# A change to a kernel

A Trainium2 kernel in raw Bass. Each change is traced through the code before it is run; then its result is given, and at the end why.

## The inputs

From the reference program:

~~~python
kernel_name = 'mk_gnn_resnorm_d2_gnn_r64_11d99d'
~~~

The reference program's inputs, by name, type and shape:

~~~text
x: float32 [50000, 256]
src: int32 [25000]
dst: int32 [25000]
edge_weight: float32 [25000]
node_vec: float32 [50000]
L0_gnn_W_mean: float32 [256, 256]
L0_gnn_b_mean: float32 [256]
L0_gnn_W_ego: float32 [256, 128]
L0_gnn_b_ego: float32 [128]
L0_gnn_W_nb: float32 [256, 128]
L0_gnn_b_nb: float32 [128]
L0_gnn_gate_weight: float32 []
L0_gnn_gate_bias: float32 []
L1_gnn_W1: float32 [4, 256, 256]
L1_gnn_b1: float32 [4, 256]
L1_gnn_W2: float32 [4, 256, 64]
L1_gnn_b2: float32 [4, 64]
L1_gnn_A1: float32 [4, 129, 129]
L1_gnn_ab1: float32 [4, 129]
L1_gnn_A2: float32 [4, 129, 1]
L1_gnn_ab2: float32 [4, 1]
~~~

## The kernel

This version passes the check below. Parts that the changes do not touch are left out, as marked.

~~~python
import numpy as np
import concourse.bass as bass
from concourse import mybir
from contextlib import ExitStack
F32, F32R, F16 = mybir.dt.float32, mybir.dt.float32r, mybir.dt.float16
BF16, I32 = mybir.dt.bfloat16, mybir.dt.int32
ALU, ACT = mybir.AluOpType, mybir.ActivationFunctionType
AX = mybir.AxisListType
P, D = 128, 256
HEADS, HID, FEAT = 4, 256, 64
ATT = 2 * FEAT + 1
EPS = 1e-5
HALF = 5
CHUNK = 4
class Steps:
    def __init__(self, eng, sem):
        self.eng, self.sem, self.base, self.n = eng, sem, 0, 0
    def done(self, ins):
        ins.then_inc(self.sem, 1)
        self.n += 1
    def wait(self, back=0):
        self.eng.wait_ge(self.sem, self.base + (self.n - back))
    def loop(self, n, body):
        first = self.base + self.n
        body(0)
        per = self.base + self.n - first
        if n > 1:
            with self.eng.Fori(1, n) as j:
                self.base, self.n = j * per + first, 0
                body(j)
                assert self.n == per
        self.base, self.n = first + n * per, 0
# ... lines 33 to 63 left out
def after(t, k):
    return not isinstance(t, int) or t >= k
def row1(ap):
    return ap.unsqueeze(0)
def build(nc, x, src, dst, edge_weight, node_vec, W_mean, b_mean, W_ego, b_ego, W_nb, b_nb, gate_weight,
          gate_bias, W1, b1, W2, b2, A1, ab1, A2, ab2, out):
    N, E = x.shape[0], src.shape[0]
    NT = N // P
    ITER = NT // (2 * HALF)
    assert ITER * 2 * HALF == NT
    EC, ER = E // P, E % P
    ET = EC + 1
# ... lines 76 to 78 left out
    with ExitStack() as ctx:
        def sb(n, s, d=F32):
            return ctx.enter_context(nc.sbuf_tensor(n, s, d))
        def sem(n):
            return ctx.enter_context(nc.semaphore(n))
        part = [ExitStack()]
        def tmp(n, s, d=F32):
            return part[0].enter_context(nc.sbuf_tensor(n, s, d))
        def give_back():
# ... lines 88 to 94 stand in the diff
        rec_mid = nc.dram_tensor("rec_mid", [P * ET, 4], F32).ap()
        edge_tab = nc.dram_tensor("edge_tab", [ET, P, 2 * D], F32).ap()
        DIG = 256
        ident = sb("ident", [P, P])
# ... lines 99 to 105 stand in the diff
        bias3 = sb("bias3", [3, NB], BF16)
        gwb = sb("gwb", [P, 2])
        w_node = sb("w_node", [P, 2, 384])
        w_nb = sb("w_nb", [P, 2, 384])
# ... lines 110 to 119 left out
        rec = sb("rec", [P, ET, 4])
        tmp_i = sb("tmp_i", [P, 2, ET], I32)
# ... lines 122 to 126 left out
        pad_neg = sb("pad_neg", [P, ET])
# ... lines 128 to 140 stand in the diff
        ones16 = sb("ones16", [P, P], F16)
# ... lines 142 to 149 stand in the diff
        in_sem = sem("inputs_loaded")
# ... lines 151 to 155 left out
        s_bias = sem("bias_parts")
# ... lines 157 to 163 stand in the diff
        pool_hop, dve_hop = sem("pool_hop"), sem("dve_hop")
        pc = [0]
        with nc.Block() as block:
            @block.sync
            def _(sp):
                n = [0]
                def load(dst_, src_):
                    sp.dma_start(dst_, src_).then_inc(in_sem, 16)
                    n[0] += 1
                sp.wait_ge(const_ready, 1)
# ... lines 174 to 207 left out
                sp.wait_ge(s_bias, 1)
                for k in range(3):
                    sp.dma_start(bias3[k:k + 1, :], bias_part[:, k, :]).then_inc(s_bias3, 16)
                sp.wait_ge(s_bias3, 48)
            loaded = pc[0]
            @block.gpsimd
            def _(pool):
# ... lines 215 to 220 left out
                hop.wait()
# ... lines 222 to 231 left out
                hop.wait()
# ... lines 233 to 236 left out
                hop.wait()
                pool.sem_inc(const_ready, 1)
            @block.scalar
# ... lines 240 to 252 stand in the diff
                v = nc.vector
                st = Steps(dve, dve1)
# ... lines 255 to 264 left out
                st.done(v.tensor_single_scalar(tmp_i[:, 1, :], tmp_i[:, 0, :], DIG - 1, ALU.bitwise_and))
                st.wait()
# ... lines 267 to 280 stand in the diff
                st.done(v.tensor_tensor(rest_down[:, :], rest16[:, :], ident[:, :], ALU.subtract))
                st.wait()
                st.done(v.scalar_tensor_tensor(out=rest_down[:, :], in0=ident[:, :], scalar=-float(BASE),
# ... lines 284 to 297 left out
                v.tensor_copy(bias_part[:, 2, :], bias_row[:, :]).then_inc(s_bias, 1)
# ... lines 299 to 305 stand in the diff
        stats = tmp("stats", [P, TEN, 6])
# ... lines 307 to 310 left out
        nb_s = tmp("nb_s", [P, TEN])
        x_in = [sem(f"x_in{s}") for s in range(2)]
        h_out = [sem(f"h_out{s}") for s in range(2)]
        o_out = [sem(f"o_out{s}") for s in range(2)]
        xt_ready, xt_copied, p_ready = sem("xt_ready"), sem("xt_copied"), sem("p_ready")
        a_done, h_done, s_done = sem("a_done"), sem("h_done"), sem("s_done")
        mv_done, var_ready, sd_ready, r_done, nb_ready, o_done = (sem(n) for n in (
            "mv_done", "var_ready", "sd_ready", "r_done", "nb_ready", "o_done"))
        x_main = x[0:P * NT].rearrange("(p t) d -> p t d", p=P)
        c_main = hc_tab[0:P * NT].rearrange("(p t) two d -> p t two d", p=P)
        h_main = hc_tab[0:P * NT].rearrange("(p t) two d -> p t two d", p=P)
# ... lines 322 to 328 stand in the diff
        first_at = tmp("first_at", [P, 2 * DIG])
# ... lines 330 to 332 left out
        sel_i = tmp("sel_i", [P, SR, 2, CHUNK], I32)
        idx1 = tmp("idx1", [P, SR, CHUNK], I32)
        rec_slot = tmp("rec_slot", [P, SR, CHUNK, 4])
# ... lines 336 to 342 stand in the diff
        slot_full = sem("slot_full")
        rec_out = [sem(f"rec_out{b}") for b in range(SR)]
        rec_in = sem("rec_in")
        CHUNKS_IN = [len(range(b, NCH, SR)) for b in range(SR)]
# ... lines 347 to 353 stand in the diff
        all_one = tmp("all_one", [P, ET])
        row_a = tmp("row_a", [P, ET])
        row_b = tmp("row_b", [P, ET])
        own_row = tmp("own_row", [P, 1])
# ... lines 358 to 380 stand in the diff
            return j - begin // TEN + w // TEN, w % TEN
# ... lines 382 to 400 left out
        with nc.Block() as block:
            @block.sync
            def _(sp):
                def load(j, s):
                    if later(j):
                        sp.wait_ge(a_done, j * TEN + (s + 1) * HALF - TEN)
                    sp.dma_start(X[s][:, :, :], x_main[:, bass.ds(j * TEN + s * HALF, HALF), :])\
# ... lines 408 to 422 stand in the diff
                    elif s == 0:
# ... lines 424 to 440 stand in the diff
                for s in range(2):
                    store_o(ITER - 2, s)
                    half(ITER - 1, s, False)
                for s in range(2):
                    store_o(ITER - 1, s)
                for s in range(2):
# ... lines 447 to 453 stand in the diff
                sp.wait_ge(o_out[0], 16 * ITER + 16)
            @block.gpsimd
            def _(pool):
# ... lines 457 to 479 stand in the diff
                            pool.wait_ge(rec_out[b], (n + k * CHUNKS_IN[b]) * 64)
                        pool.sem_inc(pool_hop, 1)
                        g.tensor_copy(rec_slot[:, b, :, :], source[:, bass.ds(c * CHUNK, CHUNK), :])\
                            .then_inc(slot_full, 1)
                    def place(c, b, n):
# ... lines 485 to 487 left out
                        for q in range(CHUNK):
                            g.indirect_dma_start(out=table,
                                                 out_offset=bass.IndirectOffsetOnAxis(idx1[:, b, q:q + 1], 0),
                                                 in_=rec_slot[:, b, q, :], in_offset=None).then_inc(rec_out[b], 16)
# ... lines 492 to 495 left out
                g.dma_start(rec2[:, :, :], rec_mid.rearrange("(p t) f -> p t f", p=P)).then_inc(rec_in, 16)
                pool.wait_ge(rec_in, 16)
                sort_pass(1, rec2, rec_tab)
                flat = rec_tab.rearrange("(p t) f -> p t f", p=P)
                g.dma_start(rec[:, :, :], flat).then_inc(rec_in, 16)
                with nc.allow_non_contiguous_dma(reason="one key for each partition"):
                    g.dma_start(edge_key[0:P - 1, 0:1], flat[1:P, 0, 0:1]).then_inc(rec_in, 16)
                    g.dma_start(edge_key[1:P, 1:2], flat[0:P - 1, ET - 1, 0:1]).then_inc(rec_in, 16)
                pool.wait_ge(c_zeroed, 16 * (NT // ZT + 2))
                pool.wait_ge(tab_ready, 1)
                def index(t, q, n):
                    if q % RS:
                        return
                    many = min(RS, ET - t) if isinstance(t, int) else RS
                    if after(t, 2 * RS):
                        for r in range(RS):
                            pool.wait_ge(cn_out[r], (n * 2 + q // RS - 1) * 16)
                    pool.sem_inc(pool_hop, 1)
                    g.tensor_copy(e_idx[:, q:q + many, :], idx_s[:, bass.ds(t, many), :]).then_inc(i_full, many)
                def fetch(t, q, n):
                    pool.wait_ge(i_full, t + 1)
                    if after(t, RS):
                        pool.wait_ge(acc_ready, t - (RS - 1))
                    pool.sem_inc(pool_hop, 1)
                    g.indirect_dma_start(out=xg[q % RS][:, :], out_offset=None, in_=x,
                                         in_offset=bass.IndirectOffsetOnAxis(e_idx[:, q, 0:1], 0))\
                        .then_inc(xg_in[q % RS], 16)
                def put(t, q, n):
                    pool.wait_ge(cn_ready, t + 1)
                    pool.sem_inc(pool_hop, 1)
                    g.indirect_dma_start(out=hc_halves, out_offset=bass.IndirectOffsetOnAxis(e_idx[:, q, 2:3], 0),
                                         in_=cn[q % RS][:, :], in_offset=None, bounds_check=last_half, oob_is_err=False)\
                        .then_inc(cn_out[q % RS], 16)
# ... lines 529 to 538 stand in the diff
            def _(act):
                a = nc.scalar
                def copy_x(t, i):
# ... lines 542 to 544 left out
                    a.activation(xT[i % XR][:, :], bank[0][:, 0:D], ACT.Copy).then_inc(xt_copied, 1)
# ... lines 546 to 557 left out
                def norm(t, half, i):
                    s, k = i // HALF, i % HALF
# ... lines 560 to 584 stand in the diff
                    if not isinstance(t, int) or 1 <= t <= ET:
                        main_part(t - 1, (k - 1) % RS, r * 2 + (k - 1) // RS)
                def side(j, i, part):
                    now = j * TEN + i if isinstance(j, int) else None
                    for k, begin in enumerate((SORT1, SORT2)):
                        if part == 1 + k or now is not None and begin <= now < begin + PAIRS:
                            select(k, *pairs(j, i, begin))
                    if part == 3 or now is not None and SUMS < now:
# ... lines 593 to 600 stand in the diff
                    if now == FIX + 3:
                        act.wait_ge(turned, ET + 1)
                        a.activation(accT[0][:, :], bank[5][:, 0:D], ACT.Copy).then_inc(turned_out, 1)
# ... lines 604 to 629 left out
            def _(dve):
                v = nc.vector
                st = Steps(dve, dve3)
                def first(t, i):
                    s, k = i // HALF, i % HALF
                    dve.wait_ge(p_ready, t + 1)
                    if after(t, TEN):
# ... lines 637 to 655 stand in the diff
                    for k in range(n):
                        ins = v.bn_aggr(mv[:, s * HALF + k, :], stats[:, s * HALF + k, :])
                    ins.then_inc(mv_done, 1)
# ... lines 659 to 668 left out
                def count_tile(t, q):
                    if after(t, 8):
                        dve.wait_ge(oh_used, t - 7)
                    for d in range(2):
                        ins = v.tensor_scalar(oh[:, q, d * DIG:(d + 1) * DIG], iota_d[:, :],
                                              dig[:, d, bass.ds(t, 1)], None, ALU.is_equal)
                    ins.then_inc(oh_ready, 1)
# ... lines 676 to 687 left out
                def second_digits():
                    dve.wait_ge(rec_in, 16)
# ... lines 690 to 732 left out
                def sort_step(k, begin, j, i, part):
                    now = j * TEN + i if isinstance(j, int) else None
# ... lines 735 to 747 left out
                key = rec[:, :, 0]
                def tables():
                    dve.wait_ge(rec_in, 64)
                    st.done(v.memset(all_one[:, :], 1.0))
# ... lines 752 to 758 stand in the diff
                    st.done(v.tensor_tensor(ends[:, ET - 1:ET], rec[:, ET - 1, 0:1], edge_key[:, 0:1], ALU.not_equal))
# ... lines 760 to 766 stand in the diff
                                            ALU.mult))
# ... lines 768 to 793 left out
                    st.done(v.tensor_tensor(idx_s[:, :, 3], key, ends[:, :], ALU.add))
# ... lines 795 to 810 stand in the diff
                    st.done(v.scalar_tensor_tensor(out=earlier_same[:, :], in0=bank[5][:, 0:P],
# ... lines 812 to 818 stand in the diff
                    dve.wait_ge(carry_out, 1)
                    st.done(v.tensor_copy(deg_all[:, 0:1], bank[4][:, D:D + 1]))
# ... lines 821 to 825 left out
                    st.done(v.reciprocal(deg_all[:, 1:2], deg_all[:, 0:1]))
# ... lines 827 to 841 stand in the diff
                        dve.wait_ge(turned, t - (RS - 1))
                    if after(t, 1):
                        dve.wait_ge(acc_ready, t)
# ... lines 845 to 860 stand in the diff
                        for t, k, r in tiles24(j, i, CNT):
                            if not isinstance(t, int) or t < ET:
# ... lines 863 to 871 left out
                    if now == TABLES + 1:
# ... lines 873 to 882 stand in the diff
                        first(j * TEN + i, i)
# ... lines 884 to 907 left out
            def _(pe):
                t_ = nc.tensor
                def turn(t, i, jx):
# ... lines 911 to 917 left out
                    ins.then_inc(xt_ready, 1)
                def product(t, i):
# ... lines 920 to 927 left out
                    ins.then_inc(p_ready, 1)
                def count_tile(t, q):
                    pe.wait_ge(oh_ready, t + 1)
                    t_.matmul(bank[5][:, :], ones16[:, :], oh[:, q, :], start=isinstance(t, int) and t == 0,
                              stop=isinstance(t, int) and t == ET - 1, skip_group_check=True).then_inc(oh_used, 1)
# ... lines 933 to 941 left out
                def rest(k, s, w):
# ... lines 943 to 953 left out
                def sort_step(k, s, w, r):
                    if isinstance(s, int) and s == 0:
                        start_places(k)
                    else:
                        rest(k, s - 1, w - 1)
# ... lines 959 to 975 stand in the diff
                    if not isinstance(t, int) or t < ET:
                        turn_sum(t, k % RS)
                    if not isinstance(t, int) or 1 <= t <= ET:
                        product_sum(t - 1, (k - 1) % RS)
# ... lines 980 to 985 left out
                def turn_carry():
                    pe.wait_ge(carry_out, 1)
                    for c in range(2):
                        ins = t_.transpose(bank[5][:, c * P:(c + 1) * P], carry[:, c * P:(c + 1) * P], ident[:, :])
# ... lines 990 to 996 stand in the diff
                    ins.then_inc(prod_ready, 1)
                def side(j, i, part):
                    now = j * TEN + i if isinstance(j, int) else None
# ... lines 1000 to 1006 left out
                    if part == 3 or now is not None and SUMS < now:
                        for t, k, r in tiles24(j, i, SUMS, 1):
# ... lines 1009 to 1014 stand in the diff
                        {1: carries, 2: turn_carry, 4: product_carry}[now - FIX]()
# ... lines 1016 to 1025 left out
                product(NT, 0)
# ... lines 1027 to 1033 stand in the diff
        u_mv = [tmp(f"u_mv{s}", [P, 4, 2]) for s in range(2)]
# ... lines 1035 to 1047 left out
        base_ready = sem("base_ready")
# ... lines 1049 to 1055 stand in the diff
         cat_ready, f_turned, f_ready, a_ready, at_read, dots_done, sc_done, el_full) = (sem(n) for n in names)
        x_out = [sem(f"x_out{s}") for s in range(2)]
        f_out = [sem(f"f_out{s}") for s in range(2)]
        with nc.Block() as block:
            @block.gpsimd
            def _(pool):
                g = nc.gpsimd
                def fetch(u, s):
                    if after(u, 2):
                        pool.wait_ge(u_in[s], (u - s) * 32)
                        pool.wait_ge(u_sum, u - 1)
                    pool.sem_inc(pool_hop, 1)
                    g.tensor_copy(u_idx[:, s, :, :], idx_s[:, bass.ds(u * 2, 2), :]).then_inc(u_full, 1)
                    pool.wait_ge(u_full, u + 1)
                    pool.sem_inc(pool_hop, 1)
                    for b in range(2):
                        g.indirect_dma_start(out=u_hc[s][:, b, :], out_offset=None, in_=hc_rows,
                                             in_offset=bass.IndirectOffsetOnAxis(u_idx[:, s, b, 1:2], 0))\
                            .then_inc(u_in[s], 16)
                        g.indirect_dma_start(out=u_hc[s][:, 2 + b, :], out_offset=None, in_=hc_rows,
                                             in_offset=bass.IndirectOffsetOnAxis(u_idx[:, s, b, 0:1], 0))\
                            .then_inc(u_in[s], 16)
                def start_scores(u, s):
                    for b in range(2):
# ... lines 1080 to 1082 left out
                        g.tensor_copy(e_pool[:, b, 0:1], rec[:, bass.ds(u * 2 + b, 1), 2]).then_inc(el_full, 1)
# ... lines 1084 to 1107 left out
            def _(act):
# ... lines 1109 to 1112 left out
                def norm(u, s):
# ... lines 1114 to 1117 left out
                    for k in range(4):
                        a.activation(u_x[s][:, k, :], u_h[s][:, k, :], ACT.Identity, bias=u_nb[:, k:k + 1],
                                     scale=u_r[:, k:k + 1]).then_inc(v_x, 1)
                def high(u, s):
# ... lines 1122 to 1124 left out
                    for c in range(2):
                        a.activation(xh[:, c, :], bank[c][:, :], ACT.Copy).then_inc(t_high, 1)
# ... lines 1127 to 1132 left out
                def features(u, k):
# ... lines 1134 to 1136 left out
                    for h in range(2):
                        a.activation(catT[k][:, h, :, :], bank[4 + k][:, h * 2 * P:(h + 1) * 2 * P]
                                     .rearrange("p (b e) -> p b e", b=2), ACT.Identity,
                                     bias=b2c[:, 2 * k + h:2 * k + h + 1]).then_inc(cat_ready, 1)
# ... lines 1141 to 1148 left out
            def _(dve):
                v = nc.vector
                def stat(u, s):
                    dve.wait_ge(u_in[s], (u - s) * 32 + 64)
# ... lines 1153 to 1160 stand in the diff
                    dve.wait_ge(v_stat, u * 4 + 4)
# ... lines 1162 to 1166 left out
                def scale(u, s):
# ... lines 1168 to 1564 left out
~~~

## The check

Each version is built for the chip and then run in the instruction-level simulator with its race detector on. The run must end, and the outputs must be finite and agree with the reference within bounds. A version can fail by a data race, a semaphore race, a deadlock, NaN or inf, wrong values, a read of memory that it has not written, or a refusal by the build. The simulator fills memory that was never written with NaN and refuses most reads of bytes that still belong to an earlier tile.

## Change 1, to the kernel above

~~~diff
--- before.py
+++ after.py
@@ -88,7 +88,9 @@
             part[0].close()
             part[0] = ExitStack()
         bank = [ctx.enter_context(nc.psum_tensor(f"bank{i}", [P, 512], F32)) for i in range(8)]
-        hc_tab = nc.dram_tensor("hc_tab", [N + P, 2, D], F32).ap()
+        U = D + P
+        GATE, OMG = U + D, U + D + 1
+        hc_tab = nc.dram_tensor("hc_tab", [N + P, 2, U], F32).ap()
         hc_rows = hc_tab.rearrange("n two d -> n (two d)")
         hc_halves = hc_tab.rearrange("n two d -> (n two) d")
         rec_tab = nc.dram_tensor("rec_tab", [P * ET, 4], F32).ap()
@@ -99,7 +101,7 @@
         iota_d = sb("iota_d", [P, DIG], F16)
         iota_p = sb("iota_p", [P, 1])
         below = sb("below", [P, P])
-        zero_row = sb("zero_row", [P, D])
+        zero_row = sb("zero_row", [P, U])
         ones3 = sb("ones3", [3, P], BF16)
         NB = 512
         AB = HEADS * ATT
@@ -128,13 +130,11 @@
         head_n = sb("head_n", [P, 4])
         fix_i = sb("fix_i", [P, 4], I32)
         earlier_same = sb("earlier_same", [P, P])
-        gate_e = sb("gate_e", [P, ET, 2])
         score = sb("score", [P, ET, HEADS])
         wgt = sb("wgt", [P, ET, HEADS])
         e_idx = sb("e_idx", [P, 24, 4], I32)
         nv = sb("nv", [P, NT + 1])
-        gate_n = sb("gate_n", [P, NT + 1])
-        omg_n = sb("omg_n", [P, NT + 1])
+        gates = sb("gates", [P, NT + 1, 2])
         dig = sb("dig", [P, 2, ET])
         earlier16 = sb("earlier16", [P, P], F16)
         rest16 = sb("rest16", [P, P], F16)
@@ -142,8 +142,6 @@
         one_row = sb("one_row", [P, DIG])
         BASE = 1 << 15
         assert P * ET < BASE
-        nv_idx = sb("nv_idx", [P, ET], I32)
-        nv_mask = sb("nv_mask", [P, 4, ET])
         ident16 = sb("ident16", [P, P], F16)
         earlier_up = sb("earlier_up", [P, P], F16)
         rest_down = sb("rest_down", [P, P], F16)
@@ -157,7 +155,7 @@
         s_bias3 = sem("bias3_loaded")
         c_zeroed = sem("c_zeroed")
         ZT = 15
-        assert NT % (2 * ZT) == 0
+        assert NT % ZT == 0
         dve1 = sem("dve1")
         act1 = sem("act1")
         act_hop = sem("act_hop")
@@ -240,13 +238,13 @@
             def _(act):
                 st = Steps(act, act1)
                 act.wait_ge(in_sem, loaded)
-                st.done(nc.scalar.activation(gate_n[:, :], nv[:, :], ACT.Sigmoid, bias=gwb[:, 1:2], scale=gwb[:, 0:1]))
-                st.wait()
-                st.done(nc.scalar.activation(omg_n[:, :], gate_n[:, :], ACT.Copy, bias=1.0, scale=-1.0))
+                st.done(nc.scalar.activation(gates[:, :, 0], nv[:, :], ACT.Sigmoid, bias=gwb[:, 1:2], scale=gwb[:, 0:1]))
+                st.wait()
+                st.done(nc.scalar.activation(gates[:, :, 1], gates[:, :, 0], ACT.Copy, bias=1.0, scale=-1.0))
                 st.done(nc.scalar.activation(w1h[:, :, :], w1f[:, :, :], ACT.Copy))
                 rest = N - P * NT
-                act.dma_start(hc_tab[P * NT:N, 1, :], zero_row[0:rest, :]).then_inc(c_zeroed, 16)
-                act.dma_start(hc_tab[N:N + P, :, :], zero_row[:, :].unsqueeze(1).to_broadcast([P, 2, D]))\
+                act.dma_start(hc_tab[P * NT:N, 0, :], zero_row[0:rest, :]).then_inc(c_zeroed, 16)
+                act.dma_start(hc_tab[N:N + P, :, :], zero_row[:, :].unsqueeze(1).to_broadcast([P, 2, U]))\
                     .then_inc(c_zeroed, 16)
             @block.vector
             def _(dve):
@@ -267,14 +265,8 @@
                 st.done(v.tensor_copy(dig[:, 0, :], tmp_i[:, 1, :]))
                 st.wait()
                 st.done(v.tensor_single_scalar(tmp_i[:, 1, :], tmp_i[:, 0, :], 8, ALU.arith_shift_right))
-                st.done(v.tensor_single_scalar(nv_idx[:, :], tmp_i[:, 0, :], 2, ALU.arith_shift_right))
                 st.wait()
                 st.done(v.tensor_copy(dig[:, 1, :], tmp_i[:, 1, :]))
-                st.wait()
-                st.done(v.tensor_single_scalar(tmp_i[:, 1, :], tmp_i[:, 0, :], 3, ALU.bitwise_and))
-                st.wait()
-                for k in range(4):
-                    st.done(v.tensor_single_scalar(nv_mask[:, k, :], tmp_i[:, 1, :], k, ALU.is_equal))
                 st.done(v.tensor_copy(ident16[:, :], ident[:, :]))
                 st.done(v.scalar_tensor_tensor(out=earlier_up[:, :], in0=ident[:, :], scalar=float(BASE),
                                                in1=below[:, :], op0=ALU.mult, op1=ALU.add))
@@ -299,7 +291,7 @@
         give_back()
         TEN = 2 * HALF
         X = [tmp(f"X{s}", [P, HALF, D]) for s in range(2)]
-        H = [tmp(f"H{s}", [P, HALF, D]) for s in range(2)]
+        H = [tmp(f"H{s}", [P, HALF, U]) for s in range(2)]
         O = [tmp(f"O{s}", [P, HALF, D]) for s in range(2)]
         XR = 5
         xT = [tmp(f"xT{b}", [P, D]) for b in range(XR)]
@@ -322,7 +314,6 @@
         o_main = out[0:P * NT].rearrange("(p t) d -> p t d", p=P)
         PAIRS = ET // 2
         rec2 = tmp("rec2", [P, ET, 4])
-        nv_got = tmp("nv_got", [P, ET, 4])
         oh = tmp("oh", [P, 8, 2 * DIG], F16)
         hist = tmp("hist", [P, 2 * DIG])
         scan = tmp("scan", [P, 2 * DIG])
@@ -336,7 +327,6 @@
         junk = tmp("junk", [P, 2, 2, DIG])
         first_low = tmp("first_low", [P, 2 * DIG])
         BANKS = ((4, 6), (5, 7))
-        nv_in, nv_step = sem("nv_in"), sem("nv_step")
         oh_ready, oh_used, first_ready, look_b = (sem(n) for n in "oh_ready oh_used first_ready look_b".split())
         pair_ready, look_a, sel_a, sel_b, conv_done, conv_shifted, idx_ready = (sem(n) for n in (
             "pair_ready look_a sel_a sel_b conv_done conv_shifted idx_ready").split())
@@ -347,7 +337,6 @@
         RS = 12
         SLOTS = [len(range(q, ET, RS)) for q in range(RS)]
         BIG = float(1 << 20)
-        share = tmp("share", [P, ET, 2])
         ends = tmp("ends", [P, ET])
         in_head = tmp("in_head", [P, ET])
         count = tmp("count", [P, ET])
@@ -358,23 +347,24 @@
         goes_on = tmp("goes_on", [P, 1])
         xg = [tmp(f"xg{q}", [P, D]) for q in range(RS)]
         acc = [tmp(f"acc{q}", [P, D]) for q in range(RS)]
-        cn = [tmp(f"cn{q}", [P, D]) for q in range(RS)]
+        cn = [tmp(f"cn{q}", [P, U]) for q in range(RS)]
         accT = [tmp(f"accT{b}", [P, D]) for b in range(2)]
         carry = tmp("carry", [P, D])
-        head_c = tmp("head_c", [P, D])
+        head_c = tmp("head_c", [P, U])
+        carry_c = tmp("carry_c", [P, U])
         deg_all = tmp("deg_all", [P, 2])
-        tab_ready, dve3, act3 = sem("tab_ready"), sem("dve3"), sem("act3")
+        tab_ready, dve3 = sem("tab_ready"), sem("dve3")
         i_full = sem("i_full")
         xg_in = [sem(f"xg_in{q}") for q in range(RS)]
         cn_out = [sem(f"cn_out{q}") for q in range(RS)]
-        acc_ready, turned, turned_out, prod_ready, main_ready, cn_ready = (sem(n) for n in (
-            "acc_ready", "turned", "turned_out", "prod_ready", "main_ready", "cn_ready"))
+        acc_ready, turned, turned_out, prod_ready, cn_ready = (sem(n) for n in (
+            "acc_ready", "turned", "turned_out", "prod_ready", "cn_ready"))
         first_turned, mask_ready, carry_ready, carry_out, head_in, fix_ready, fix_out = (sem(n) for n in (
             "first_turned", "mask_ready", "carry_ready", "carry_out", "head_in", "fix_ready", "fix_out"))
         LASTR = (ET - 1) % RS
         CNT, FIRST, SORT1, SORT2, TABLES, SUMS, FIX = 0, 83, 85, 189, 291, 293, 378
         AT = [0, 2, 4, 7, 9, 12, 14, 16, 19, 21]
-        SIDE_LAG = 5
+        TURNS, PRODS = (3, 4), (5, 6, 7)
         LOOPS = ((2, 8), (10, 18), (19, 28), (30, 37))
         def run(j, i, begin):
             w = i - begin % TEN
@@ -408,15 +398,15 @@
                         .then_inc(x_in[s], 16)
                 def store(j, s):
                     sp.wait_ge(h_done, j * TEN + (s + 1) * HALF)
-                    sp.dma_start(h_main[:, bass.ds(j * TEN + s * HALF, HALF), 0, :], H[s][:, :, :])\
+                    sp.dma_start(h_main[:, bass.ds(j * TEN + s * HALF, HALF), 1, :], H[s][:, :, :])\
                         .then_inc(h_out[s], 16)
                 def store_o(j, s):
                     sp.wait_ge(o_done, j * TEN + (s + 1) * HALF)
                     sp.dma_start(o_main[:, bass.ds(j * TEN + s * HALF, HALF), :], O[s][:, :, :])\
                         .then_inc(o_out[s], 16)
-                def clear(j, s):
-                    sp.dma_start(c_main[:, bass.ds((j * 2 + s) * ZT, ZT), 1, :],
-                                 zero_row[:, :].unsqueeze(1).to_broadcast([P, ZT, D])).then_inc(c_zeroed, 16)
+                def clear(j):
+                    sp.dma_start(c_main[:, bass.ds(j * ZT, ZT), 0, :],
+                                 zero_row[:, :].unsqueeze(1).to_broadcast([P, ZT, U])).then_inc(c_zeroed, 16)
                 def half(j, s, clears):
                     if not isinstance(j, int) or j < ITER - 1:
                         load(j + 1, s)
@@ -424,17 +414,17 @@
                         sp.wait_ge(a_done, NT - HALF)
                         sp.dma_start(X[0][:, 0, :], x[N - P:N]).then_inc(x_in[0], 16)
                     store(j, s)
-                    if clears:
-                        clear(j, s)
+                    if clears and s == 0:
+                        clear(j)
                 load(0, 0)
                 load(0, 1)
                 for s in range(2):
                     half(0, s, True)
-                with sp.Fori(1, NT // ZT // 2) as j:
+                with sp.Fori(1, NT // ZT) as j:
                     for s in range(2):
                         store_o(j - 1, s)
                         half(j, s, True)
-                with sp.Fori(NT // ZT // 2, ITER - 1) as j:
+                with sp.Fori(NT // ZT, ITER - 1) as j:
                     for s in range(2):
                         store_o(j - 1, s)
                         half(j, s, False)
@@ -447,7 +437,7 @@
                     sp.wait_ge(h_out[s], 16 * ITER)
                     sp.wait_ge(o_out[s], 16 * ITER)
                 sp.wait_ge(h_done, NT + 1)
-                sp.dma_start(hc_tab[N - P:N, 0, :], H[0][:, 0, :]).then_inc(h_out[0], 16)
+                sp.dma_start(hc_tab[N - P:N, 1, :], H[0][:, 0, :]).then_inc(h_out[0], 16)
                 sp.wait_ge(o_done, NT + 1)
                 sp.dma_start(out[N - P:N], O[0][:, 0, :]).then_inc(o_out[0], 16)
                 sp.wait_ge(h_out[0], 16 * ITER + 16)
@@ -457,23 +447,6 @@
                 g = nc.gpsimd
                 last = pool.to_reg(N - 1)
                 last_half = pool.to_reg(2 * (N + P) - 1)
-                last_four = pool.to_reg(N // 4 - 1)
-                hop = Steps(pool, nv_step)
-                hop.done(g.memset(nv_got[:, :, :], 0.0))
-                hop.wait()
-                for t in range(ET):
-                    g.indirect_dma_start(
-                        out=nv_got[:, t, :], out_offset=None, in_=node_vec.rearrange("(n four) -> n four", four=4),
-                        in_offset=bass.IndirectOffsetOnAxis(nv_idx[:, t:t + 1], 0),
-                        bounds_check=last_four, oob_is_err=False).then_inc(nv_in, 16)
-                pool.wait_ge(nv_in, 16 * ET)
-                hop.done(g.tensor_tensor(nv_got[:, :, :], nv_got[:, :, :],
-                                         nv_mask[:, :, :].rearrange("p k t -> p t k"), ALU.mult))
-                hop.wait()
-                hop.done(g.tensor_tensor(nv_got[:, :, 0:2], nv_got[:, :, 0:2], nv_got[:, :, 2:4], ALU.add))
-                hop.wait()
-                hop.done(g.tensor_tensor(rec[:, :, 3], nv_got[:, :, 0], nv_got[:, :, 1], ALU.add))
-                hop.wait()
                 def sort_pass(k, source, table):
                     def fill(c, b, n):
                         if k or after(c, SR):
@@ -529,10 +502,10 @@
                 ringed(pool, ET, 2 * RS, [(put, 10), (index, 0), (fetch, 0)])
                 for q in range(RS):
                     pool.wait_ge(cn_out[q], SLOTS[q] * 16)
-                g.dma_start(head_c[:, :], hc_tab[N:N + P, 1, :]).then_inc(head_in, 16)
+                g.dma_start(head_c[:, :], hc_tab[N:N + P, 0, :]).then_inc(head_in, 16)
                 pool.wait_ge(fix_ready, 1)
                 g.indirect_dma_start(out=hc_halves, out_offset=bass.IndirectOffsetOnAxis(fix_i[:, 0:1], 0),
-                                     in_=carry[:, :], in_offset=None, bounds_check=last_half, oob_is_err=False)\
+                                     in_=carry_c[:, :], in_offset=None, bounds_check=last_half, oob_is_err=False)\
                     .then_inc(fix_out, 16)
                 pool.wait_ge(fix_out, 16)
             @block.scalar
@@ -560,25 +533,19 @@
                     act.wait_ge(nb_ready, half + 1)
                     if after(t, TEN) and k == 0:
                         act.wait_ge(o_out[s], (half - s) * 8)
-                    a.activation(O[s][:, k, :], H[s][:, k, :], ACT.Identity, bias=nb_s[:, i:i + 1],
+                    a.activation(O[s][:, k, :], H[s][:, k, 0:D], ACT.Identity, bias=nb_s[:, i:i + 1],
                                  scale=r_s[:, i:i + 1]).then_inc(o_done, 1)
-                def gates():
-                    act.wait_ge(rec_in, 64)
-                    a.activation(gate_e[:, :, 1], rec[:, :, 3], ACT.Sigmoid, bias=gwb[:, 1:2], scale=gwb[:, 0:1])\
-                        .then_inc(act3, 1)
-                    act.wait_ge(act3, 1)
-                    a.activation(gate_e[:, :, 0], gate_e[:, :, 1], ACT.Copy, bias=1.0, scale=-1.0).then_inc(act3, 1)
                 def copy_sum(t, q):
                     act.wait_ge(turned, t + 1)
                     if after(t, 2):
                         act.wait_ge(prod_ready, t - 1)
-                    a.activation(accT[q % 2][:, :], bank[3][:, 0:D], ACT.Copy).then_inc(turned_out, 1)
+                    a.activation(accT[q % 2][:, :], bank[TURNS[q % 2]][:, 0:D], ACT.Copy).then_inc(turned_out, 1)
                 def main_part(t, q, n):
                     act.wait_ge(prod_ready, t + 1)
                     if after(t, RS):
                         act.wait_ge(cn_out[q], n * 16)
-                    a.activation(cn[q][:, :], bank[4 + q % 4][:, 0:D], ACT.Copy, scale=share[:, bass.ds(t, 1), 0])\
-                        .then_inc(main_ready, 1)
+                    a.activation(cn[q][:, :], bank[PRODS[q % 3]][:, 0:U], ACT.Copy, scale=row_b[:, bass.ds(t, 1)])\
+                        .then_inc(cn_ready, 1)
                 def sums(t, k, r):
                     if not isinstance(t, int) or t < ET:
                         copy_sum(t, k % RS)
@@ -593,8 +560,6 @@
                         for t, k, r in tiles24(j, i, SUMS, 1):
                             if not isinstance(t, int) or t <= ET:
                                 sums(t, k, r)
-                    if now == TABLES + 1:
-                        gates()
                     if now == FIX + 1:
                         act.wait_ge(carry_ready, 1)
                         a.activation(carry[:, :], bank[4][:, 0:D], ACT.Copy).then_inc(carry_out, 1)
@@ -637,19 +602,22 @@
                         dve.wait_ge(o_done, t - (TEN - 1))
                         if k == 0:
                             dve.wait_ge(h_out[s], (t - i) // TEN * 16 if isinstance(t, int) else hround[0] * 16)
-                    v.scalar_tensor_tensor(out=H[s][:, k, :], in0=bank[1 + i % 2][:, 0:D],
-                                           scalar=omg_n[:, bass.ds(t, 1)], in1=X[s][:, k, :], op0=ALU.mult,
+                    if k == 0:
+                        many = HALF if not isinstance(t, int) or t < NT else 1
+                        v.tensor_copy(H[s][:, 0:many, D:D + 2], gates[:, bass.ds(t, many), :])
+                    v.scalar_tensor_tensor(out=H[s][:, k, 0:D], in0=bank[1 + i % 2][:, 0:D],
+                                           scalar=gates[:, bass.ds(t, 1), 1], in1=X[s][:, k, :], op0=ALU.mult,
                                            op1=ALU.add).then_inc(a_done, 1)
                 def add(t, i):
                     s, k = i // HALF, i % HALF
                     dve.wait_ge(a_done, t + 1)
-                    v.scalar_tensor_tensor(out=H[s][:, k, :], in0=bank[1 + i % 2][:, D:2 * D],
-                                           scalar=gate_n[:, bass.ds(t, 1)], in1=H[s][:, k, :], op0=ALU.mult,
+                    v.scalar_tensor_tensor(out=H[s][:, k, 0:D], in0=bank[1 + i % 2][:, D:2 * D],
+                                           scalar=gates[:, bass.ds(t, 1), 0], in1=H[s][:, k, 0:D], op0=ALU.mult,
                                            op1=ALU.add).then_inc(h_done, 1)
                 def stat(t, i):
                     s, k = i // HALF, i % HALF
                     dve.wait_ge(h_done, t + 1)
-                    v.bn_stats(stats[:, i, :], H[s][:, k, :]).then_inc(s_done, 1)
+                    v.bn_stats(stats[:, i, :], H[s][:, k, 0:D]).then_inc(s_done, 1)
                 def variances(t_end, half, s, n):
                     dve.wait_ge(s_done, t_end)
                     dve.sem_inc(dve_hop, 1)
@@ -752,7 +720,7 @@
                     st.done(v.memset(acc[RS - 1][:, :], 0.0))
                     st.done(v.memset(same[:, :], 0.0))
                     st.done(v.memset(idx_s[:, :, :], 0))
-                    st.done(v.tensor_scalar(own_row[:, :], iota_p[:, :], 2.0, float(2 * N + 1), ALU.mult, ALU.add))
+                    st.done(v.tensor_scalar(own_row[:, :], iota_p[:, :], 2.0, float(2 * N), ALU.mult, ALU.add))
                     st.wait()
                     st.done(v.tensor_tensor(same[:, 1:ET], rec[:, 1:ET, 0], rec[:, 0:ET - 1, 0], ALU.is_equal))
                     st.done(v.tensor_tensor(goes_on[:, :], rec[:, 0, 0:1], edge_key[:, 1:2], ALU.is_equal))
@@ -760,7 +728,7 @@
                     st.done(v.tensor_scalar(pad_neg[:, :], key, float(N), None, ALU.is_ge))
                     st.done(v.tensor_copy(idx_s[:, :, 0], rec[:, :, 1]))
                     st.done(v.tensor_scalar(idx_s[:, :, 1], key, float(N - 1), None, ALU.min))
-                    st.done(v.tensor_scalar(row_a[:, :], key, 2.0, 1.0, ALU.mult, ALU.add))
+                    st.done(v.tensor_scalar(row_a[:, :], key, 2.0, None, ALU.mult))
                     st.wait()
                     st.done(v.tensor_scalar(ends[:, 0:ET - 1], same[:, 1:ET], -1.0, 1.0, ALU.mult, ALU.add))
                     st.done(v.tensor_scalar(in_head[:, :], key, rec[:, 0, 0:1], goes_on[:, :], ALU.is_equal,
@@ -795,16 +763,13 @@
                     st.wait()
                     dve.sem_inc(tab_ready, 1)
                 def shares():
-                    dve.wait_ge(act3, 2)
-                    st.done(v.tensor_tensor(share[:, :, 0], gate_e[:, :, 0], row_b[:, :], ALU.mult))
-                    st.done(v.tensor_tensor(share[:, :, 1], gate_e[:, :, 1], row_b[:, :], ALU.mult))
                     st.done(v.tensor_scalar(head_n[:, 2:3], head_n[:, 1:2], -BIG, BIG, ALU.mult, ALU.add))
                     st.done(v.tensor_scalar(pad_neg[:, :], pad_neg[:, :], -1e30, None, ALU.mult))
                     st.wait()
                     dve.sem_inc(tab_ready, 1)
                 def fix_rows():
                     st.done(v.tensor_tensor(fix_i[:, 1:2], head_n[:, 2:3], rec[:, 0, 0:1], ALU.add))
-                    st.done(v.scalar_tensor_tensor(out=head_n[:, 3:4], in0=rec[:, 0, 0:1], scalar=2.0,
+                    st.done(v.scalar_tensor_tensor(out=fix_i[:, 0:1], in0=rec[:, 0, 0:1], scalar=2.0,
                                                    in1=head_n[:, 2:3], op0=ALU.mult, op1=ALU.add))
                     st.done(v.tensor_tensor_scan(count[:, :], same[:, :], all_one[:, :], 0.0, ALU.mult, ALU.add))
                     dve.wait_ge(first_turned, 1)
@@ -812,7 +777,6 @@
                                                    scalar=rec[:, ET - 1, 0:1], in1=below[:, :], op0=ALU.is_equal,
                                                    op1=ALU.mult))
                     st.wait()
-                    st.done(v.tensor_scalar(fix_i[:, 0:1], head_n[:, 3:4], 1.0, None, ALU.add))
                     st.wait()
                     dve.sem_inc(mask_ready, 1)
                 def fix_degree():
@@ -827,15 +791,9 @@
                 def fix_sum():
                     dve.wait_ge(head_in, 16)
                     dve.wait_ge(prod_ready, ET + 1)
-                    st.done(v.scalar_tensor_tensor(out=head_c[:, :], in0=bank[6][:, 0:D], scalar=gate_e[:, 0, 0:1],
-                                                   in1=head_c[:, :], op0=ALU.mult, op1=ALU.add))
-                    st.wait()
-                    st.done(v.scalar_tensor_tensor(out=head_c[:, P:D], in0=bank[6][:, D:D + P],
-                                                   scalar=gate_e[:, 0, 1:2], in1=head_c[:, P:D], op0=ALU.mult,
-                                                   op1=ALU.add))
-                    st.wait()
-                    dve.wait_ge(turned, ET + 1)
-                    v.tensor_scalar(carry[:, :], head_c[:, :], deg_all[:, 1:2], None, ALU.mult).then_inc(fix_ready, 1)
+                    st.done(v.tensor_tensor(head_c[:, :], bank[6][:, 0:U], head_c[:, :], ALU.add))
+                    st.wait()
+                    v.tensor_scalar(carry_c[:, :], head_c[:, :], deg_all[:, 1:2], None, ALU.mult).then_inc(fix_ready, 1)
                 def run_sum(t, q, n):
                     dve.wait_ge(xg_in[q], n * 16 + 16)
                     if after(t, RS):
@@ -845,16 +803,6 @@
                     v.scalar_tensor_tensor(out=acc[q][:, :], in0=acc[(q - 1) % RS][:, :],
                                            scalar=same[:, bass.ds(t, 1)], in1=xg[q][:, :], op0=ALU.mult,
                                            op1=ALU.add).then_inc(acc_ready, 1)
-                def side_part(t, q):
-                    dve.wait_ge(main_ready, t + 1)
-                    v.scalar_tensor_tensor(out=cn[q][:, P:D], in0=bank[4 + q % 4][:, D:D + P],
-                                           scalar=share[:, bass.ds(t, 1), 1], in1=cn[q][:, P:D], op0=ALU.mult,
-                                           op1=ALU.add).then_inc(cn_ready, 1)
-                def sums(t, k, r):
-                    if not isinstance(t, int) or SIDE_LAG <= t < ET + SIDE_LAG:
-                        side_part(t - SIDE_LAG, (k - SIDE_LAG) % RS)
-                    if not isinstance(t, int) or t < ET:
-                        run_sum(t, k % RS, r * 2 + k // RS)
                 def side(j, i, part):
                     now = j * TEN + i if isinstance(j, int) else None
                     if part == 0 or now is not None and now < FIRST:
@@ -873,10 +821,13 @@
                         shares()
                     if part == 3 or now is not None and SUMS <= now:
                         for t, k, r in tiles24(j, i, SUMS):
-                            sums(t, k, r)
+                            if not isinstance(t, int) or t < ET:
+                                run_sum(t, k % RS, r * 2 + k // RS)
                     if now is not None and now - FIX in (0, 2, 5):
                         {0: fix_rows, 2: fix_degree, 5: fix_sum}[now - FIX]()
                 hround = [0]
+                for s in range(2):
+                    v.memset(H[s][:, :, D + 2:U], 0.0)
                 def round_(j, part):
                     hround[0] = j
                     for i in range(TEN):
@@ -959,17 +910,18 @@
                     look(k, s, w)
                 def turn_sum(t, q):
                     pe.wait_ge(acc_ready, t + 1)
-                    if after(t, 1):
-                        pe.wait_ge(turned_out, t)
+                    if after(t, 2):
+                        pe.wait_ge(turned_out, t - 1)
                     for c in range(2):
-                        ins = t_.transpose(bank[3][:, c * P:(c + 1) * P], acc[q][:, c * P:(c + 1) * P], ident[:, :])
+                        ins = t_.transpose(bank[TURNS[q % 2]][:, c * P:(c + 1) * P], acc[q][:, c * P:(c + 1) * P],
+                                           ident[:, :])
                     ins.then_inc(turned, 1)
                 def product_sum(t, q):
                     pe.wait_ge(turned_out, t + 1)
-                    if after(t, 4):
-                        pe.wait_ge(cn_ready, t - 3)
+                    if after(t, 3):
+                        pe.wait_ge(cn_ready, t - 2)
                     for c in range(2):
-                        ins = t_.matmul(bank[4 + q % 4][:, 0:384], accT[q % 2][:, c * P:(c + 1) * P], w_nb[:, c, :],
+                        ins = t_.matmul(bank[PRODS[q % 3]][:, 0:U], accT[q % 2][:, c * P:(c + 1) * P], w_nb[:, c, :],
                                         start=c == 0, stop=c == 1)
                     ins.then_inc(prod_ready, 1)
                 def sums(t, k, r):
@@ -990,7 +942,6 @@
                     ins.then_inc(turned, 1)
                 def product_carry():
                     pe.wait_ge(turned_out, ET + 1)
-                    pe.wait_ge(cn_ready, ET)
                     for c in range(2):
                         ins = t_.matmul(bank[6][:, 0:384], accT[0][:, c * P:(c + 1) * P], w_nb[:, c, :],
                                         start=c == 0, stop=c == 1)
@@ -1009,6 +960,7 @@
                             if not isinstance(t, int) or t <= ET:
                                 sums(t, k, r)
                     if now == FIX:
+                        pe.wait_ge(cn_ready, ET)
                         t_.transpose(bank[5][:, 0:P], rec[:, 0, 0:1].to_broadcast([P, P]), ident[:, :])\
                             .then_inc(first_turned, 1)
                     if now is not None and now - FIX in (1, 2, 4):
@@ -1027,7 +979,7 @@
         give_back()
         US = ET // 2
         u_idx = tmp("u_idx", [P, 2, 2, 4], I32)
-        u_hc = [tmp(f"u_hc{s}", [P, 4, 2 * D]) for s in range(2)]
+        u_hc = [tmp(f"u_hc{s}", [P, 4, 2 * U]) for s in range(2)]
         u_h = [tmp(f"u_h{s}", [P, 4, D]) for s in range(2)]
         u_x = [tmp(f"u_x{s}", [P, 4, D]) for s in range(2)]
         u_st = tmp("u_st", [P, 4, 6])
@@ -1049,7 +1001,7 @@
         d_slot = tmp("d_slot", [P, 2, HEADS])
         u_full = sem("u_full")
         u_in = [sem(f"u_in{s}") for s in range(2)]
-        u_sum = sem("u_sum")
+        u_mean, u_sum = sem("u_mean"), sem("u_sum")
         names = ("v_stat v_mv v_var v_sd v_r v_nb v_x t_ready t_high t_low w1_ready act_hid dve_hid w2_ready "
                  "cat_ready f_turned f_ready a_ready at_read dots_done sc_done el_full").split()
         (v_stat, v_mv, v_var, v_sd, v_r, v_nb, v_x, t_ready, t_high, t_low, w1_ready, act_hid, dve_hid, w2_ready,
@@ -1153,8 +1105,17 @@
                     if after(u, 2):
                         dve.wait_ge(v_x, u * 4 - 4)
                     dve.sem_inc(dve_hop, 1)
-                    v.tensor_tensor(u_h[s][:, :, :], u_hc[s][:, :, 0:D], u_hc[s][:, :, D:2 * D], ALU.add)\
-                        .then_inc(u_sum, 1)
+                    for k in range(4):
+                        ins = v.scalar_tensor_tensor(out=u_h[s][:, k, :], in0=u_hc[s][:, k, 0:D],
+                                                     scalar=u_hc[s][:, k, OMG:OMG + 1], in1=u_hc[s][:, k, U:U + D],
+                                                     op0=ALU.mult, op1=ALU.add)
+                    ins.then_inc(u_mean, 1)
+                    dve.wait_ge(u_mean, u + 1)
+                    for k in range(4):
+                        ins = v.scalar_tensor_tensor(out=u_h[s][:, k, P:D], in0=u_hc[s][:, k, D:U],
+                                                     scalar=u_hc[s][:, k, GATE:GATE + 1], in1=u_h[s][:, k, P:D],
+                                                     op0=ALU.mult, op1=ALU.add)
+                    ins.then_inc(u_sum, 1)
                     dve.wait_ge(u_sum, u + 1)
                     for k in range(4):
                         v.bn_stats(u_st[:, k, :], u_h[s][:, k, :]).then_inc(v_stat, 1)
~~~

### Trace

1. The hunks, in order.
- `U = 384`, `GATE = 640`, `OMG = 641`; `hc_tab` is `[N+P, 2, U]`; `zero_row`, `H`, `cn`, `head_c` widen to U; `carry_c` is new; `u_hc` is `[P,4,768]`.
- `gate_n`/`omg_n` merge into `gates`; `gate_e`, `share`, the `nv_*` buffers and `nv_in`, `nv_step`, `act3`, `main_ready` go.
- The halves swap: sums in half 0, H in half 1; zeroing DMAs, `store`, `clear`, `own_row`, `row_a`, `fix_i`, `head_c` load follow.
- `clear` runs once per j; Fori bounds change.
- `copy_sum`/`turn_sum` use banks 3, 4; `main_part`/`product_sum` use banks 5, 6, 7; `main_part` now increments `cn_ready`.
- `first` gains a `tensor_copy` into `H[..., D:D+2]`; a memset of `H[..., D+2:U]` precedes the rounds.
- `fix_sum` writes `carry_c`; `pe.wait_ge(cn_ready, ET)` moves to `now == FIX`.
- The third block's `stat` gains `u_mean` and eight `scalar_tensor_tensor`.

2. `c_zeroed`. `clear(0)` runs at j = 0, then once for j = 1 .. NT//ZT−1: NT//ZT clears. With the two ACT DMAs this gives `16 * (NT // ZT + 2)`, the Pool's wait. FIX = 378 and +5 suggest ITER = 39, NT = 390: 26 clears, rows 0..389, and `Fori(26, 38)` is non-empty. The count agrees.

3. Indices. `row_a = 2*key`, `own_row = 2p + 2N`, `fix_i[:,0] = 2*key + head_n[:,2]` all name half 0 in `hc_halves`, and `head_c` loads `hc_tab[N:N+P, 0, :]`. In a `u_hc` row, columns 0:384 are half 0, 384:640 are H, 640 and 641 are `gates[...,0]` and `gates[...,1]`. The old formula was omg·c[0:D] plus gate·c[D:U] on columns P:D; the new one is the same, with the gate taken from the gathered row. Layout consistent.

4. Writers of the new bytes. `H[:, :, 258:384]`: the memset. `H[:, :, 256:258]`: the copy in `first`. For the tail, t = 390, `many = 1`, `gates[:, 390, :]` lies within NT+1. `cn[q][:, 0:U]`: the whole row from ACT. The `zero_row` memset is not printed.

5. Is the memset ordered before `store(0, s)`? It carries no increment. `store` waits `h_done >= 5`, incremented by `add`, a later VectorE instruction. The Trainium skill, "PSUM — Partial Sum Buffer", states that the VectorE queue is strict FIFO and that an engine-attached update fires on completion. `add(0)` waits `a_done >= 1`, from an instruction behind the memset. The chain memset, `first`, `a_done`, `add`, `h_done`, SP closes it. No VectorE instruction reads those columns.

6. The copy in `first`. It also carries no increment; the next instruction increments `a_done` and touches disjoint columns 0:D. Against the previous `store` of `H[s]`: at k = 0 `dve.wait_ge(h_out[s], ...)` precedes it for t ≥ 10; at t = 10 it waits 16, the first store of half 0. `norm` now reads only 0:D. `gates` is written in the earlier block. Both hazards have their wait.

7. Banks 3/4 in the sums. `turn_sum(t)` writes `TURNS[q%2]`, and RS = 12 is even, so parity follows t. t = 0: bank 3, t = 1: bank 4, no wait; t = 2: bank 3, waits `turned_out >= 1`, the copy of t = 0; t = 101: waits 100, the copy of t = 99 from the same bank. `copy_sum(t)` waits `turned >= t+1`, and `prod_ready >= t-1` frees `accT[q%2]`. Ordered.

8. Banks 5/6/7. 12 is divisible by 3. `product_sum(3)` writes bank 5 after `cn_ready >= 1`, now incremented by the ACT read `main_part(0)` of bank 5; t = 100 waits 98, the read at t = 97. 384 fp32 fit a bank. `put(t)` waits `cn_ready >= t+1`; `main_part` waits `cn_out[q] >= n*16` before overwriting `cn[q]`. Each `cn_ready` value has one source.

9. Cycle test. ACT order per step: `copy_sum(t)`, `main_part(t-1)`; PE: `turn_sum(t)`, `product_sum(t-1)`. `turn_sum(t)` needs copy t−2, `product_sum(t-1)` needs copy t−1 and main t−4, `main_part(t-1)` needs `product_sum(t-1)`. `main_part(t)` needs `put(t-12)`; Pool issues `put` with lag 10 behind `fetch`, and `fetch(t)` needs `acc_ready >= t-11`, `run_sum(t)` needs `turned >= t-11`. Every dependency points to a lower index or an earlier stage. Dropping `side_part` only removes waits from VectorE.

10. Bank 4 handed from the sort to the sums. `BANKS` uses 4..7 during the sort. Formerly `product_sum(0)` was the first write of bank 4; now `turn_sum(1)` is, behind `acc_ready >= 2`. That follows `xg_in`, hence Pool's `fetch`, which follows both `sort_pass` calls and `tab_ready`. The sort's bank reads feed the indices those passes scatter with, so they lie upstream.

11. Is `row_b` ready for `main_part`? The old `share` was formed from `row_b` in `shares`, and `shares` no longer writes anything that `main_part` reads. `tables` ends with `st.wait()` and `sem_inc(tab_ready, 1)`; Pool waits `tab_ready >= 1`; then `fetch`, `run_sum`, `turn_sum`, `product_sum`, `prod_ready`, ACT. The lines that write `row_b` are not printed. `shares` does not write it, and the chain covers everything in `tables`.

12. The fix-up. At FIX the PE waits `cn_ready >= ET`, so all `main_part` reads of banks 5..7 are complete before the transpose into bank 5 and `product_carry` into bank 6. `carries` is not printed; ACT reads its result in bank 4. The last `copy_sum` of bank 4 precedes `turned_out >= ET`, which `product_sum(ET-1)` waited on. The removed `dve.wait_ge(turned, ET + 1)` guarded the overwrite of `carry`; `carry_c` is a fresh buffer, read by Pool after `fix_ready`. `fix_rows` still waits with `st.wait()` before `mask_ready`, and `fix_i` reaches Pool through `fix_ready`. `tensor_tensor(head_c, bank[6], head_c)` has one PSUM input.

13. The removed Pool block. Its waits were `nv_step` and `nv_in`. It wrote `rec[:, :, 3]`; `fill` still copies all four columns of `rec` into `rec_slot`. Who writes column 3 now? The initialisation of `rec` in the first block is not printed; `rec` has four columns, of which 0, 1, 2 have printed readers. If no memset or load covers column 3, `g.tensor_copy(rec_slot..., source[...])` at the first chunk reads unwritten bytes. No printed line reads column 3 for arithmetic after `gates()` is removed. The diff adds no writer.

14. Third block. `u_h[s]` overwrite waits `v_x`; the `u_mean >= u+1` wait separates the write of `u_h` from its in-place update; `u_sum` follows the last `u_hc` read and gates Pool's `fetch(u+2)`. Both tensor inputs start at partition 0. `u_hc` grows by 8 KiB in total; in the middle part the widening adds about 12 KiB and removals return several; no total can be formed.

15. Weighing. The bank and semaphore changes close on printed waits. The open point is step 13: the only printed writer of `rec[:, :, 3]` ahead of the first `fill` is gone while the whole-record copy stays, which would be an unwritten read on every schedule if the unprinted setup leaves that column alone; padding records in `rec` need initialisation there, which may cover it. No printed line establishes the fault. The riskiest new access otherwise is the unsignalled copy into `H[..., D:D+2]`, closed by `h_out[s]` before it and `h_done` after it. The forecast is a pass, with an unwritten read as the leading alternative.

Verdict before the run: it passes the check (chance of passing: 60 in 100).

### Result

The version passed the check.

## Why change 1 passed

A near version produced NaN or inf:

~~~text
NonfiniteError: hc_tab has 16128 nan elements, 16.40625% of the runs that the gather moves
~~~

From that version to this one (the hunks that bear on the fault; 7 others are left out):

~~~diff
--- before.py
+++ after.py
@@ -90,5 +90,5 @@
         bank = [ctx.enter_context(nc.psum_tensor(f"bank{i}", [P, 512], F32)) for i in range(8)]
         U = D + P
-        GATE, OMG = D, D + 1
+        GATE, OMG = U + D, U + D + 1
         hc_tab = nc.dram_tensor("hc_tab", [N + P, 2, U], F32).ap()
         hc_rows = hc_tab.rearrange("n two d -> n (two d)")
@@ -292,5 +292,5 @@
         TEN = 2 * HALF
         X = [tmp(f"X{s}", [P, HALF, D]) for s in range(2)]
-        H = [tmp(f"H{s}", [P, HALF, D + 2]) for s in range(2)]
+        H = [tmp(f"H{s}", [P, HALF, U]) for s in range(2)]
         O = [tmp(f"O{s}", [P, HALF, D]) for s in range(2)]
         XR = 5
@@ -399,5 +399,5 @@
                 def store(j, s):
                     sp.wait_ge(h_done, j * TEN + (s + 1) * HALF)
-                    sp.dma_start(h_main[:, bass.ds(j * TEN + s * HALF, HALF), 0, 0:D + 2], H[s][:, :, :])\
+                    sp.dma_start(h_main[:, bass.ds(j * TEN + s * HALF, HALF), 1, :], H[s][:, :, :])\
                         .then_inc(h_out[s], 16)
                 def store_o(j, s):
@@ -438,5 +438,5 @@
                     sp.wait_ge(o_out[s], 16 * ITER)
                 sp.wait_ge(h_done, NT + 1)
-                sp.dma_start(hc_tab[N - P:N, 0, 0:D + 2], H[0][:, 0, :]).then_inc(h_out[0], 16)
+                sp.dma_start(hc_tab[N - P:N, 1, :], H[0][:, 0, :]).then_inc(h_out[0], 16)
                 sp.wait_ge(o_done, NT + 1)
                 sp.dma_start(out[N - P:N], O[0][:, 0, :]).then_inc(o_out[0], 16)
@@ -828,4 +827,6 @@
                         {0: fix_rows, 2: fix_degree, 5: fix_sum}[now - FIX]()
                 hround = [0]
+                for s in range(2):
+                    v.memset(H[s][:, :, D + 2:U], 0.0)
                 def round_(j, part):
                     hround[0] = j
@@ -1106,11 +1107,11 @@
                     dve.sem_inc(dve_hop, 1)
                     for k in range(4):
-                        ins = v.scalar_tensor_tensor(out=u_h[s][:, k, :], in0=u_hc[s][:, k, U:U + D],
-                                                     scalar=u_hc[s][:, k, OMG:OMG + 1], in1=u_hc[s][:, k, 0:D],
+                        ins = v.scalar_tensor_tensor(out=u_h[s][:, k, :], in0=u_hc[s][:, k, 0:D],
+                                                     scalar=u_hc[s][:, k, OMG:OMG + 1], in1=u_hc[s][:, k, U:U + D],
                                                      op0=ALU.mult, op1=ALU.add)
                     ins.then_inc(u_mean, 1)
                     dve.wait_ge(u_mean, u + 1)
                     for k in range(4):
-                        ins = v.scalar_tensor_tensor(out=u_h[s][:, k, P:D], in0=u_hc[s][:, k, U + D:2 * U],
+                        ins = v.scalar_tensor_tensor(out=u_h[s][:, k, P:D], in0=u_hc[s][:, k, D:U],
                                                      scalar=u_hc[s][:, k, GATE:GATE + 1], in1=u_h[s][:, k, P:D],
                                                      op0=ALU.mult, op1=ALU.add)
~~~

The weakest place was the third block's gather from `hc_rows`, which moves whole rows of `2 * U` = 768 columns into `u_hc`, used or not. Every column of `hc_tab` therefore needs a writer. Half 0 has the clears from `zero_row` and the `cn` scatters. Half 1 comes from `H`, now `[P, HALF, U]` and stored whole (`1, :]`): `first` and `add` write 0:256, the `gates` copy writes 256:258, and `v.memset(H[s][:, :, D + 2:U], 0.0)` writes 258:384.

The near version had `H` at `D + 2`, no memset, and stored only `0:D + 2` of its half. That left 384 − 258 = 126 columns of each row unwritten. One gather moves 128 rows: 128 × 126 = 16128 NaN, and 126 / 768 = 16.40625%, both figures of the message. The original kernel had no gap, since each half was exactly `D` wide.

The rule comes from the message and the check: never-written memory is NaN, and a gather that moves it is refused. No printed arithmetic in `stat` reads those columns, so on a chip the near version would likely be unharmed (not run).

The trace in hindsight. Step 4 decided it by naming a writer for every new column of the widened `H`, the memset for 258:384 among them; step 3 fixed the row layout. The trace never said that the whole-row gather is what makes those columns matter, and step 15 ranked other accesses as riskier.

Step 2 guessed ITER = 39 and NT = 390. Steps 4, 10, 11, 12 and 13 rested on left-out lines (`zero_row` memset, the sort's bank reads, `row_b`, `carries`, `rec` setup). The pass settles step 13's doubt about `rec[:, :, 3]` and step 14's space doubt for this check only. Step 5 took memset completion from FIFO order.

To carry over. When a DRAM table's rows are widened and an indirect gather moves whole rows, list a writer for every column of the row, padding included, even where no arithmetic reads it.
